# A change to a kernel

A Trainium2 kernel in raw Bass. Each change is traced through the code before it is run; then its result is given, and at the end why.

## The inputs

From the reference program:

~~~python
kernel_name = 'mk_metaformer_d2_conv_nhwc256_r4_8f92ba'
~~~

The reference program's inputs, by name, type and shape:

~~~text
x: float32 [4, 16, 16, 64]
L0_conv_Wq: float32 [64, 64]
L0_conv_Wk: float32 [64, 64]
L0_conv_Wv: float32 [64, 64]
L0_conv_w_lr: float32 [64]
L0_conv_w_forget: float32 [64]
L0_conv_w_eta: float32 [64]
L0_conv_w1_0: float32 [64, 128]
L0_conv_w2_0: float32 [128, 64]
L0_conv_w1_1: float32 [64, 128]
L0_conv_w2_1: float32 [128, 64]
L0_ffn_Wr: float32 [64, 8]
L0_ffn_br: float32 [8]
L0_ffn_ln_g: float32 [8, 64]
L0_ffn_ln_b: float32 [8, 64]
L0_ffn_W1: float32 [8, 64, 256]
L0_ffn_b1: float32 [8, 256]
L0_ffn_W2: float32 [8, 256, 64]
L0_ffn_b2: float32 [8, 64]
L1_conv_w1: float32 [1, 1, 64, 16]
L1_conv_b1: float32 [1, 1, 1, 16]
L1_conv_w2: float32 [3, 3, 64, 16]
L1_conv_b2: float32 [1, 1, 1, 16]
L1_conv_w3: float32 [1, 1, 64, 1]
L1_conv_b3: float32 [1, 1, 1, 1]
L1_ffn_U_i: float32 [64, 64]
L1_ffn_V_i: float32 [64, 64]
L1_ffn_b_i: float32 [64]
L1_ffn_U_f: float32 [64, 64]
L1_ffn_V_f: float32 [64, 64]
L1_ffn_b_f: float32 [64]
L1_ffn_U_c: float32 [64, 64]
L1_ffn_V_c: float32 [64, 64]
L1_ffn_b_c: float32 [64]
L1_ffn_U_o: float32 [64, 64]
L1_ffn_V_o: float32 [64, 64]
L1_ffn_b_o: float32 [64]
~~~

## The kernel

This version passes the check below. Parts that the changes do not touch are left out, as marked.

~~~python
from contextlib import ExitStack
import concourse.bass as bass
from concourse import mybir
import numpy as np
F32 = mybir.dt.float32
ALU = mybir.AluOpType
ACT = mybir.ActivationFunctionType
AX = mybir.AxisListType.X
B, T, C, D = 4, 16, 16, 64
DE = 128
NTOK = B * T * C
NT = NTOK // 128
E, H, HC = 8, 256, 2
W = 16
S = W * W
PADW = W + 2
KAPPA = 0.044715
RT2PI = float(np.sqrt(2.0 / np.pi))
CH = 16
FILL, FILL_N = 3, 512
LEAD = 6
AFTER = (8, 14, 10, 4, 0, 20, 4, 28)
BUSY = (10, 4, 4, 2, 2, 0, 5, 5, 4, 0, 4, 2)
MEM_UN = 4
TP = T + MEM_UN
def wide(ap, n):
    return bass.AP(ap.tensor, ap.offset, [*ap.ap, [0, n]])
def mid(ap, n):
    return bass.AP(ap.tensor, ap.offset, [ap.ap[0], [0, n], *ap.ap[1:]])
def build(nc, i_, out):
    with ExitStack() as ctx:
        def sb(name, shape):
            return ctx.enter_context(nc.sbuf_tensor(name, shape, F32))
        names = {}
        def sem(name):
            if name not in names:
                names[name] = ctx.enter_context(nc.semaphore(name))
            return names[name]
        bk = ctx.enter_context(nc.psum_tensor("bk", [128, 8, 512], F32))
        ident = sb("ident", [128, 128])
        wqkv = sb("wqkv", [128, 3 * D])
        wgate = sb("wgate", [128, 3])
        gaff = sb("gaff", [3, 2])
        gsel = sb("gsel", [3, 3, 128])
        memw = sb("memw", [128, 2 * DE])
        wr = sb("wr", [128, E])
        br = sb("br", [128, E])
        lng = sb("lng", [D, E])
        lnb = sb("lnb", [D + 1, E])
        w1 = sb("w1", [D + 1, E, H])
        w1g = sb("w1g", [128, E, H])
        w2 = sb("w2", [128, E, HC, D])
        b2 = sb("b2", [E, D])
        c1p = sb("c1p", [D + 1, 4, D + 1])
        c1last = sb("c1last", [D + 1, D + 1])
        cw = sb("cw", [128, 6, 9, 128])
        cb2 = sb("cb2", [128, 1])
        w3 = sb("w3", [128, D])
        b3 = sb("b3", [128, 1])
        lu = sb("lu", [D + 1, 3, D])
        lv = sb("lv", [D, 3, D])
        notfirst = sb("notfirst", [128, NT * E])
        xs = sb("xs", [128, NT, D])
        xc = sb("xc", [128, NT, D])
        bst = sb("bst", [128, NT, 6])
        mv = sb("mv", [128, NT, 2])
        xn = sb("xn", [128, NT, D])
        st = sb("st", [128, NT])
        rs = sb("rs", [128, NT])
        sd = sb("sd", [128, NT])
        nt = sb("nt", [128, 2 * NT])
        qkv2 = sb("qkv2", [128, NT, 2])
        xnT = sb("xnT", [128, NTOK])
        gS = sb("gS", [3, NTOK])
        gsum = sb("gsum", [3, B * T])
        glin = sb("glin", [3, B * T])
        gates = sb("gates", [128, 3, B, TP])
        lrtok = sb("lrtok", [128, TP])
        qksq = sb("qksq", [128, NT, 2 * D])
        qkr = sb("qkr", [128, NT, 2])
        KK = sb("KK", [128, NT, 2 * D])
        QV = sb("QV", [128, NT, 2 * D])
# ... lines 83 to 90 left out
        def part(base, n, k):
            return mem[:, base:base + n * k].rearrange("p (n k) -> p n k", n=n)
        WB = B * 2 * DE
        P = part(0, B, 2 * DE)
        M = part(WB, B, 2 * DE)
        Me = part(2 * WB, B, 2 * DE)
        Pf = part(3 * WB, B, 2 * DE)
        Q = part(4 * WB, B, 2 * DE)
# ... lines 99 to 119 left out
        FW = sb("FW", [128, 2 * DE])
# ... lines 121 to 123 left out
        XT = KK
        x2A = sb("x2A", [128, NTOK])
        t1T = sb("t1T", [128, NTOK])
        L = sb("L", [128, NT, E])
# ... lines 128 to 140 left out
        yT = [sb(f"yT{n}", [128, NTOK // 2]) for n in range(2)]
        fold = sb("fold", [128, D])
        pick3 = sb("pick3", [128, E])
        halves = QV[:, :, :].rearrange("p n c -> p (n c)")
        W3 = halves[:, 0:NTOK // 2].bitcast(mybir.dt.bfloat16)
        sel = halves[:, NTOK // 2:NTOK].bitcast(mybir.dt.bfloat16)
        rest = KK[:, :, :].rearrange("p n c -> p (n c)")
        c1a = sb("c1a", [D + 1, D + 1])
        c1b = sb("c1b", [D + 1, D + 1])
        xcT = x2A[0:D + 1]
        img = [sb(f"img{n}", [128, PADW, PADW]) for n in range(2)]
        zim = [sb(f"zim{n}", [128, PADW, PADW]) for n in range(2)]
        rz = [sb(f"rz{n}", [128, S]) for n in range(2)]
        sc0 = sb("sc0", [128, NT, D + 1])
        b3n = sb("b3n", [128, 1])
        A3 = part(3 * WB - NT * D, NT, D)
        scanned = part(3 * WB, NT, D + 1)
        prod = part(4 * WB, NT, D + 1)
        t3T = part(0, S, B)[0:D + 1]
        hist = part(S * B, S + 1, B)[0:D + 1]
        lvh = sb("lvh", [D + 1, 3, D])
        gp = sb("gp", [D, B, 3])
        og = sb("og", [D, B])
        cs = bk[0:D, 4, 0:6 * B].rearrange("p (n b k) -> p n b k", n=2, b=B)
        warm = sb("warm", [1, 2])
        idle = ctx.enter_context(nc.sbuf_tensor("idle", [128, 128 + FILL_N], mybir.dt.bfloat16))
        def inner(t):
            return t[:, 1:1 + W, 1:1 + W]
        block = ctx.enter_context(nc.Block())
        @block.sync
        def _(sp):
            sp.dma_start(xs[:, :, :], i_["x"]).then_inc(sem("ld_x"), 16)
            for dst, key, s in ((ident[:, :], "ident", "ld_id"), (wqkv[:, :], "wqkv", "ld_a"), (wgate[:, :], "wgate", "ld_a"),
                                (gaff[:, :], "gaff", "ld_g"), (gsel[:, :, :], "gsel", "ld_g"), (memw[:, :], "memw", "ld_m"),
                                (lng[:, :], "lng", "ld_w1"), (lnb[:, :], "lnb", "ld_w1"), (w1[:, :, :], "w1", "ld_w1"),
                                (w2[:, :, :, :], "w2", "ld_w2"), (b2[:, :], "b2", "ld_w2"),
                                (wr[D:128, :], "wr", "ld_r"), (br[:, :], "br", "ld_r"), (notfirst[:, :], "notfirst", "ld_r"),
                                (c1p[:, :, :], "c1p", "ld_c1"), (c1last[:, :], "c1last", "ld_c1"),
                                (w3[:, :], "w3", "ld_3"), (b3[:, :], "b3", "ld_3"), (cb2[:, :], "cb2", "ld_3"),
                                (lu[:, :, :], "lu", "ld_l"), (lv[:, :, :], "lv", "ld_l"),
                                (cw[:, :, :, :], "cw", "ld_cw")):
                sp.dma_start(dst, i_[key]).then_inc(sem(s), 16)
            sp.wait_ge(sem("x_done"), 1)
            sp.dma_start(out, xs[:, :, :]).then_inc(sem("stored"), 16)
            sp.wait_ge(sem("stored"), 16)
        @block.gpsimd
        def _(pool):
            nc.gpsimd.memset(idle[:, :], 0.0)
            nc.gpsimd.memset(xnT[:, :], 0.0).then_inc(sem("idle"), 1)
            for t in (*kcur, h1T, dT, dh1T):
                nc.gpsimd.memset(t[:, :, :], 0.0)
            nc.gpsimd.memset(M[:, :, :], 0.0)
            nc.gpsimd.memset(gates[:, :, :, :], 0.0)
            nc.gpsimd.memset(lrtok[:, :], 0.0)
            nc.gpsimd.memset(kk[:, :, S:], 0.0)
            nc.gpsimd.memset(vT[:, :, S:], 0.0)
            nc.gpsimd.memset(sc0[:, :, :], 0.0)
            nc.gpsimd.memset(gp[:, :, :], 0.0)
            for t in (*img, *zim):
                nc.gpsimd.memset(t[:, :, :], 0.0)
            nc.gpsimd.memset(qq[:, :], 0.0)
            nc.gpsimd.memset(warm[:, :], 0.0).then_inc(sem("cleared"), 1)
            def prefetch(t, n):
                nc.gpsimd.tensor_copy(kcur[n][:, :, 0:C], kview(kk, t))
                nc.gpsimd.tensor_copy(vcur[n][:, :, :], kview(vT, t))
                nc.gpsimd.tensor_copy(gcur[n][:, :, :], gates[:, :, :, bass.ds(t, 1)].rearrange("p g b o -> p g (b o)"))
                nc.gpsimd.tensor_copy(lrcur[n][:, :], lrtok[:, bass.ds(t, 1)]).then_inc(sem("pre"), 1)
            def kview(tile, t, lo=0):
                return tile[lo:128, :, bass.ds(t * C, C)]
            pool.wait_ge(sem("cleared"), 1)
            pool.wait_ge(sem("gates"), 5)
            pool.wait_ge(sem("kkT_a"), 2)
            pool.wait_ge(sem("kkT_v"), 2)
            prefetch(0, 0)
            with nc.gpsimd.Fori(0, T, MEM_UN) as i:
                for u in range(MEM_UN):
                    t = i + u
                    n = u % 2
                    pool.wait_ge(sem("pre"), t + 1)
                    pool.wait_ge(sem("m_new"), t + 1)
                    nc.gpsimd.tensor_tensor(Me[:, :, :], M[:, :, :], wide(gcur[n][:, 0, :], 2 * DE), ALU.mult)
                    nc.gpsimd.tensor_tensor(Pf[:, :, :], P[:, :, :], wide(gcur[n][:, 1, :], 2 * DE),
                                            ALU.mult).then_inc(sem("decayed"), 1)
                    pool.wait_ge(sem("decayed"), t + 1)
                    nc.gpsimd.tensor_tensor(Q[:, :, :], Pf[:, :, :], Me[:, :, :], ALU.add).then_inc(sem("Q"), 1)
                    prefetch(t + 1, 1 - n)
            pool.wait_ge(sem("pre"), T + 1)
            nc.gpsimd.memset(h1F[0:D, :], 0.0).then_inc(sem("h1F_zeros"), 1)
            nc.gpsimd.memset(w1g[:, :, :], 0.0)
            nc.gpsimd.memset(x2A[:, :], 0.0).then_inc(sem("zeros"), 1)
            pool.wait_ge(sem("zeros"), 1)
            pool.wait_ge(sem("ld_w1"), 48)
            nc.gpsimd.tensor_tensor(w1g[0:D, :, :], w1[0:D, :, :], wide(lng[:, :], H), ALU.mult).then_inc(sem("w1g"), 1)
            pool.wait_ge(sem("f_y"), 2)
            pool.wait_ge(sem("w1g"), 1)
            nc.gpsimd.memset(W3, 0.0).then_inc(sem("zeros3"), 1)
            nc.gpsimd.memset(hist[:, :, :], 0.0).then_inc(sem("h_zeros"), 1)
        @block.tensor
        def _(pe):
            up = ident[64:128, 64:128]
            def busy(count, bank):
                for _ in range(count):
                    nc.tensor.matmul(bk[:, bank, 0:512], idle[:, 0:128], idle[:, 128:128 + 512], start=True, stop=True)
            def keep_busy(place, bank):
                for _ in range(BUSY[place]):
                    nc.tensor.matmul(bk[:, bank, 0:256], idle[:, 0:128], idle[:, 128:128 + 256], start=True, stop=True)
            pe.wait_ge(sem("idle"), 1)
            busy(AFTER[2], 7)
            pe.wait_ge(sem("ld_id"), 16)
# ... lines 250 to 347 left out
                    def grad21(b):
                        r = slice(32 * b, 32 * b + C)
                        nc.tensor.matmul(bk[:, 4 + b, 192:256], g1tok[r, :], dtok[r, :], start=True, stop=True)
# ... lines 351 to 400 left out
            for n in range(NT):
                if n % 4 == 0:
                    pe.wait_ge(sem("f_g1"), n // 4 + 1)
                nc.tensor.matmul(bk[:, n // 4, (n % 4) * D:(n % 4 + 1) * D], g1F[:, n * 128:(n + 1) * 128], FW[:, DE + D:2 * DE],
                                 start=True, stop=False)
                ins = nc.tensor.matmul(bk[:, n // 4, (n % 4) * D:(n % 4 + 1) * D], h1F[:, n * 128:(n + 1) * 128], ident[:, 64:128],
                                       start=False, stop=True)
                if n % 4 == 3:
                    ins.then_inc(sem("f_y"), 1)
# ... lines 410 to 435 left out
            def up_proj(g):
                for c in range(HC):
                    k = g * HC + c
                    if k >= 4:
                        pe.wait_ge(sem("hT"), k - 3)
                    nc.tensor.matmul(bk[:, 4 + k % 4, :], w1g[:, g % E, c * 128:(c + 1) * 128],
                                     x2A[:, g // E * 512:(g // E + 1) * 512], start=True, stop=True).then_inc(sem("hid_ps"), 1)
            def spread(g):
                if g >= 2:
                    pe.wait_ge(sem("hw"), g - 1)
                nc.tensor.matmul(bk[:, g % 2, :], sel[:, g % E * 128:(g % E + 1) * 128], W3[:, g // E * 512:(g // E + 1) * 512],
                                 start=True, stop=True).then_inc(sem("spread"), 1)
            def down_proj(g):
                hf, e = g // E, g % E
                if e == 0:
                    nc.tensor.matmul(bk[0:D, 2 + hf, :], b2[:, :], W8T[:, hf * 512:(hf + 1) * 512], start=True, stop=False,
                                     skip_group_check=True)
                pe.wait_ge(sem("hw"), g + 1)
                for c in range(HC):
                    ins = nc.tensor.matmul(bk[c * D:(c + 1) * D, 2 + hf, :], w2[:, e, c, :], hT[:, e, c, :],
                                           start=(e == 0 and c == 1), stop=(e == E - 1), skip_group_check=True)
                ins.then_inc(sem("down"), 1)
            def back(hf):
                pe.wait_ge(sem("yT"), hf + 1)
                for j in range(4):
                    ins = nc.tensor.matmul(bk[:, 2 + hf, j * D:(j + 1) * D], yT[hf][:, j * 128:(j + 1) * 128], fold[:, :],
                                           start=True, stop=True)
                ins.then_inc(sem("back"), 1)
# ... lines 464 to 493 left out
            for g in range(2):
# ... lines 495 to 497 left out
                ins.then_inc(sem("c1out"), 1)
            def taps(bank, kind, src, first, last):
                for k in range(9):
                    ins = nc.tensor.matmul(bk[:, bank, 0:S], cw[:, kind, k, :], src[:, k // 3:k // 3 + W, k % 3:k % 3 + W],
                                           start=(first and k == 0), stop=(last and k == 8), skip_group_check=True)
                return ins
            busy(AFTER[6], 0)
            pe.wait_ge(sem("ld_cw"), 16)
            pe.wait_ge(sem("img"), 2)
            taps(0, 0, img[0], True, False)
            taps(0, 1, img[1], False, True).then_inc(sem("z_ps"), 1)
            taps(1, 3, img[1], True, False)
            pe.wait_ge(sem("z"), 1)
            taps(0, 2, zim[0], False, True).then_inc(sem("z_ps"), 1)
            pe.wait_ge(sem("z"), 2)
            taps(1, 4, zim[0], False, True).then_inc(sem("z_ps"), 1)
            pe.wait_ge(sem("z"), 3)
            taps(1, 5, zim[1], False, True).then_inc(sem("z_ps"), 1)
            for g in range(2):
                pe.wait_ge(sem("rz"), g + 1)
                for c in range(2):
                    ins = nc.tensor.transpose(bk[:, 2 + g, c * 128:(c + 1) * 128], rz[g][:, c * 128:(c + 1) * 128], ident[:, :])
                ins.then_inc(sem("A3_ps"), 1)
            busy(AFTER[7], 0)
            pe.wait_ge(sem("ln"), 3)
            for n in range(NT):
                ins = nc.tensor.transpose(bk[0:D, 4 + n // 4, (n % 4) * 128:(n % 4 + 1) * 128], xn[:, n, :], ident[:, :])
                if n % 4 == 3:
                    ins.then_inc(sem("t3T_ps"), 1)
            pe.wait_ge(sem("ld_l"), 32)
            pe.wait_ge(sem("t3T"), 3)
            gate_at = ((0, 0), (0, D), (1, 0))
            def inputs_part(chunk, g):
                k, row = gate_at[g]
                nc.tensor.matmul(bk[row:row + D, 2 * (chunk % 2) + k, 0:CH * B], lu[:, g, :], t3T[:, chunk * CH:(chunk + 1) * CH, :],
                                 start=True, stop=False, skip_group_check=True)
            def recurrent(s, g):
                k, row = gate_at[g]
                c = s % CH * B
                return nc.tensor.matmul(bk[row:row + D, 2 * (s // CH % 2) + k, c:c + B], lvh[:, g, :], hist[:, s, :],
                                        start=False, stop=True, skip_group_check=True)
            for g in range(3):
                inputs_part(0, g)
            pe.wait_ge(sem("h_zeros"), 1)
            for s in range(S):
                pe.wait_ge(sem("h_new"), s + 1)
                recurrent(s, 0)
                recurrent(s, 1).then_inc(sem("gates_ig"), 1)
                recurrent(s, 2).then_inc(sem("gate_o"), 1)
                fills = FILL
                if 2 <= s % CH < 5 and s // CH + 1 < S // CH:
                    inputs_part(s // CH + 1, s % CH - 2)
                    fills = max(fills - 1, 0)
                for _ in range(fills if s + 1 < S else 0):
                    nc.tensor.matmul(bk[0:D, 5, 0:FILL_N], idle[:, 0:D], idle[:, 128:128 + FILL_N], start=True, stop=True)
            pe.wait_ge(sem("h_new"), S + 1)
            for n in range(NT):
                b, c = n // 2, n % 2
                ins = nc.tensor.transpose(bk[:, 7, n * D:(n + 1) * D], hist[0:D, 1 + c * 128:1 + (c + 1) * 128, b], ident[0:D, 0:D])
            ins.then_inc(sem("hs_ps"), 1)
        @block.scalar
        def _(act):
            def table(f):
                nc.scalar.activation(warm[:, 0:1], warm[:, 1:2], f)
            def root(n):
                act.wait_ge(sem("var"), n)
                nc.scalar.activation(sd[:, :], rs[:, :], ACT.Sqrt).then_inc(sem("std"), 1)
            act.wait_ge(sem("cleared"), 1)
            table(ACT.Sqrt)
            root(1)
            for n in range(2):
                act.wait_ge(sem("xnT_ps"), n + 1)
                nc.scalar.copy(xnT[0:D, n * 512:(n + 1) * 512], bk[0:D, n, :]).then_inc(sem("xnT"), 1)
            act.wait_ge(sem("qkv_ps"), 4)
            qkv = bk[:, 4:8, 0:384].rearrange("p k (n c) -> p k n c", n=2)
# ... lines 573 to 578 left out
            for n in range(2):
                act.wait_ge(sem("glog"), n + 1)
                nc.scalar.activation(gS[:, n * 512:(n + 1) * 512], bk[0:3, 2 + n, :], ACT.Tanh, scale=0.5).then_inc(sem("gS"), 1)
            act.wait_ge(sem("kkT_ps"), 1)
            nc.scalar.copy(kk[:, 0:2, 0:S], bk[:, 0, :].rearrange("p (b s) -> p b s", b=2)).then_inc(sem("kkT_a"), 1)
# ... lines 584 to 586 left out
            def tokens(t):
                return t.rearrange("p (b c) -> p b c", b=B)[:, :, 0:C]
            with nc.scalar.Fori(0, T, MEM_UN) as i:
                for u in range(MEM_UN):
# ... lines 591 to 595 left out
                    act.wait_ge(sem("ktok_ps"), t1)
                    nc.scalar.activation(ktok[:, :], bk[:, 2, 448:448 + D], ACT.Copy, scale=lr).then_inc(sem("ktok"), 1)
                    act.wait_ge(sem("g0T_ps"), t1)
                    nc.scalar.copy(g0T[:, :, :], tokens(bk[:, 0, 0:128])).then_inc(sem("g0T"), 1)
                    act.wait_ge(sem("w11T_ps"), t1)
                    nc.scalar.copy(w11T[:, :, :].rearrange("p b e -> p (b e)"), bk[:, 3, 256:512]).then_inc(sem("w11T"), 1)
                    act.wait_ge(sem("a0u"), t1)
                    nc.scalar.activation(a0t[:, :], a0u[:, :], ACT.Tanh, scale=RT2PI * KAPPA).then_inc(sem("a0t"), 1)
                    act.wait_ge(sem("a0t"), t1)
                    nc.scalar.activation(a0s[:, :], a0t[:, :], ACT.Square).then_inc(sem("a0tq"), 1)
# ... lines 606 to 612 left out
                    act.wait_ge(sem("h1tok_ps"), t1)
                    nc.scalar.activation(h1tok[:, :], bk[:, 0, 128:128 + D], ACT.Copy, scale=lr).then_inc(sem("h1tok"), 1)
                    act.wait_ge(sem("a1u"), t1)
                    nc.scalar.activation(a1t[:, :], a1u[:, :], ACT.Tanh, scale=RT2PI * KAPPA).then_inc(sem("a1t"), 1)
                    act.wait_ge(sem("a1t"), t1)
                    nc.scalar.activation(a1s[:, :], a1t[:, :], ACT.Square).then_inc(sem("a1tq"), 1)
                    act.wait_ge(sem("w20T_ps"), t1)
                    nc.scalar.mul(w20T[64:128, :, :].rearrange("p b e -> p (b e)"), bk[0:D, 6, :], 0.5).then_inc(sem("w20T"), 1)
                    act.wait_ge(sem("dtok_ps"), t1)
                    nc.scalar.activation(dtok[:, :], bk[:, 0, 192:192 + D], ACT.Copy, scale=lr).then_inc(sem("dtok"), 1)
                    act.wait_ge(sem("da1T_ps"), t1)
                    nc.scalar.copy(da1T[:, :, :], tokens(bk[:, 1, 256:384])).then_inc(sem("da1T"), 1)
                    act.wait_ge(sem("dh1tok_ps"), t1)
                    nc.scalar.activation(dh1tok[:, :], bk[:, 0, 256:256 + D], ACT.Copy, scale=lr).then_inc(sem("dh1tok"), 1)
            for n in range(2):
                act.wait_ge(sem("f_a0"), n + 1)
# ... lines 629 to 646 left out
            def gelus(g):
                if g >= E:
                    act.wait_ge(sem("down"), g - E + 1)
                for c in range(HC):
                    act.wait_ge(sem("hid_ps"), g * HC + c + 1)
                    nc.scalar.activation(hT[:, g % E, c, :], bk[:, 4 + (g * HC + c) % 4, :], ACT.Gelu).then_inc(sem("hT"), 1)
            act.wait_ge(sem("md"), 1)
            nc.scalar.activation(p1[:, :], md[:, :], ACT.Tanh, scale=0.5).then_inc(sem("p12"), 1)
            for g in range(3):
                gelus(g)
# ... lines 657 to 661 left out
            table(ACT.Sqrt)
            root(4)
            for n in range(2):
                act.wait_ge(sem("xcT_ps"), n + 1)
                nc.scalar.copy(xcT[0:D, n * 512:(n + 1) * 512], bk[0:D, 4 + n, :]).then_inc(sem("xcT"), 1)
            for g in range(2):
                act.wait_ge(sem("c1out"), g + 1)
                nc.scalar.activation(inner(img[g]), bk[:, 2 + g, 0:S].rearrange("p (y x) -> p y x", x=W), ACT.Relu).then_inc(sem("img"), 1)
            act.wait_ge(sem("ld_3"), 48)
            act.wait_ge(sem("z"), 2)
            nc.scalar.activation(rz[0][:, :], bk[:, 0, 0:S], ACT.Relu, bias=cb2[:, 0:1]).then_inc(sem("rz"), 1)
            act.wait_ge(sem("z_ps"), 4)
            nc.scalar.activation(rz[1][:, :], bk[:, 1, 0:S], ACT.Relu, bias=cb2[:, 0:1]).then_inc(sem("rz"), 1)
            root(5)
            table(ACT.Tanh)
            act.wait_ge(sem("rec_init"), 1)
            for s in range(S):
                cols = slice(s % CH * B, (s % CH + 1) * B)
                bank = 2 * (s // CH % 2)
                act.wait_ge(sem("gates_ig"), s + 1)
                nc.scalar.activation(gp[:, :, 0:2], wide(bk[0:D, bank, cols], 2), ACT.Tanh)
                nc.scalar.activation(bk[0:D, 6, 1:3 * B:3], bk[D:2 * D, bank, cols], ACT.Tanh, scale=0.5).then_inc(sem("in_gate"), 1)
                act.wait_ge(sem("gate_o"), s + 1)
                nc.scalar.activation(og[:, :], bk[0:D, bank + 1, cols], ACT.Tanh, scale=0.5)
                act.wait_ge(sem("c_new"), s + 1)
                nc.scalar.activation(bk[0:D, 6, 16:16 + B], cs[:, s % 2, :, 2], ACT.Tanh, scale=0.5).then_inc(sem("tanh_c"), 1)
        @block.vector
        def _(dve):
            links, norms = [0], [0]
            def link(ins):
                links[0] += 1
                ins.then_inc(sem("dve"), 1)
                dve.wait_ge(sem("dve"), links[0])
            def newton(y, v, tmp):
                link(nc.vector.tensor_tensor(tmp, y, y, ALU.mult))
                link(nc.vector.scalar_tensor_tensor(tmp, tmp, -0.5, v, ALU.mult, ALU.mult))
                link(nc.vector.scalar_tensor_tensor(y, tmp, 1.5, y, ALU.add, ALU.mult))
            def rstd():
                norms[0] += 1
                dve.wait_ge(sem("std"), norms[0])
                link(nc.vector.reciprocal(sd[:, :], sd[:, :]))
                newton(sd[:, :], rs[:, :], nt[:, 0:NT])
            def norm(src, dst, eps, signal):
# ... lines 705 to 709 left out
                link(ins)
                nc.vector.tensor_scalar(rs[:, :], mv[:, :, 1], eps, None, ALU.add).then_inc(sem("var"), 1)
                nc.vector.tensor_tensor(xc[:, :, :], src, wide(mv[:, :, 0], D), ALU.subtract)
                rstd()
                ins = nc.vector.tensor_tensor(dst, xc[:, :, :], wide(sd[:, :], D), ALU.mult)
                if signal:
                    ins.then_inc(sem(signal), 1)
                return ins
            dve.wait_ge(sem("ld_x"), 16)
            norm(xs[:, :, :], xn[:, :, :], 1e-6, "ln")
# ... lines 720 to 722 left out
            link(nc.vector.tensor_reduce(qkr[:, :, :], qksq[:, :, :].rearrange("p n (a c) -> p n a c", a=2), AX, ALU.add))
            nc.vector.tensor_scalar(qkv2[:, :, :], qkr[:, :, :], 1e-24, None, ALU.max).then_inc(sem("qk_sq"), 1)
            dve.wait_ge(sem("qk_n"), 1)
            link(nc.vector.reciprocal(qkr[:, :, :], qkr[:, :, :]))
            newton(qkr[:, :, :], qkv2[:, :, :], nt[:, :].rearrange("p (n a) -> p n a", a=2))
            qkv = bk[:, 4:8, 0:384].rearrange("p k (n c) -> p k n c", n=2)
            def unit(dst, a):
                return nc.vector.tensor_tensor(dst.rearrange("p (k n) c -> p k n c", n=2), qkv[:, :, :, a * D:(a + 1) * D],
                                               wide(qkr[:, :, a].rearrange("p (k n) -> p k n", n=2), D), ALU.mult)
            unit(KK[:, :, 0:D], 1)
            unit(KK[:, :, D:2 * D], 1).then_inc(sem("KK"), 1)
# ... lines 734 to 798 left out
            link(nc.vector.tensor_tensor(FW[:, :], FW2[:, 0, :], FW2[:, 1, :], ALU.add))
            nc.vector.tensor_scalar(FW[:, :], FW[:, :], 1.0 / B, None, ALU.mult).then_inc(sem("FW"), 1)
            dve.wait_ge(sem("zeros"), 1)
            nc.vector.memset(x2A[D:D + 1, :], 1.0).then_inc(sem("x2A"), 1)
            dve.wait_ge(sem("ld_3"), 48)
            nc.vector.tensor_scalar(sc0[:, :, 1:D], mid(w3[:, 0:D - 1], NT), 1.0, None, ALU.add)
            for n in range(2):
                dve.wait_ge(sem("f_h1_ps"), n + 1)
                nc.vector.tensor_tensor(h1F[64:128, n * 512:(n + 1) * 512], bk[64:128, 4 + n, :], qq[0:D, n * 512:(n + 1) * 512],
                                        ALU.add).then_inc(sem("f_h1"), 1)
            for n in range(2):
# ... lines 810 to 812 left out
                link(ins)
            link(norm(xs[:, :, :], XT[:, :, D:2 * D], 1e-5, None))
            link(nc.vector.tensor_tensor(st[:, :], sd[:, :], sd[:, :], ALU.mult))
            link(nc.vector.tensor_tensor(rs[:, :], mv[:, :, 1], st[:, :], ALU.mult))
            nc.vector.tensor_scalar(rs[:, :], rs[:, :], 1e-5, None, ALU.add).then_inc(sem("var"), 1)
            rstd()
            nc.vector.tensor_tensor(XT[:, :, 0:D], XT[:, :, D:2 * D], wide(sd[:, :], D), ALU.mult).then_inc(sem("XT"), 1)
            for n in range(2):
                dve.wait_ge(sem("XT_ps"), n + 1)
# ... lines 822 to 824 left out
            def first_max(src, m, pick):
                link(nc.vector.tensor_reduce(m[:, :], src[:, :, :], AX, ALU.max))
                link(nc.vector.tensor_tensor(eq[:, :, :], src[:, :, :], wide(m[:, :], E), ALU.is_equal))
                flat = "p n e -> p (n e)"
                link(nc.vector.tensor_tensor_scan(cum[:, :, :].rearrange(flat), notfirst[:, :], eq[:, :, :].rearrange(flat),
                                                  0.0, ALU.mult, ALU.add))
                link(nc.vector.scalar_tensor_tensor(pick[:, :, :], cum[:, :, :], 1.0, eq[:, :, :], ALU.is_equal, ALU.mult))
            first_max(L, m1, pick1)
            link(nc.vector.scalar_tensor_tensor(L2[:, :, :], pick1[:, :, :], -3.0e38, L[:, :, :], ALU.mult, ALU.add))
            first_max(L2, m2, pick2)
            nc.vector.tensor_tensor(md[:, :], m1[:, :], m2[:, :], ALU.subtract).then_inc(sem("md"), 1)
            dve.wait_ge(sem("p12"), 1)
            nc.vector.tensor_scalar(p2[:, :], p1[:, :], -0.5, 0.5, ALU.mult, ALU.add)
            link(nc.vector.tensor_scalar(p1[:, :], p1[:, :], 0.5, 0.5, ALU.mult, ALU.add))
            link(nc.vector.tensor_tensor(pick1[:, :, :], pick1[:, :, :], wide(p1[:, :], E), ALU.mult))
            link(nc.vector.tensor_tensor(pick2[:, :, :], pick2[:, :, :], wide(p2[:, :], E), ALU.mult))
            nc.vector.tensor_tensor(W8[:, :, :], pick1[:, :, :], pick2[:, :, :], ALU.add).then_inc(sem("W8"), 1)
            nc.vector.tensor_tensor(fold[:, :], ident[:, 0:D], ident[:, D:2 * D], ALU.add)
            link(nc.vector.tensor_tensor(pick3[:, :], ident[:, 0:E], ident[:, 32:32 + E], ALU.add))
            link(nc.vector.tensor_tensor(pick3[:, :], pick3[:, :], ident[:, 64:64 + E], ALU.add))
            nc.vector.tensor_copy(sel.rearrange("p (e m) -> p e m", e=E), wide(pick3[:, :], 128)).then_inc(sem("sel"), 1)
            nc.vector.memset(t3T[D:D + 1, :, :], 1.0).then_inc(sem("t3T"), 1)
            dve.wait_ge(sem("ld_l"), 32)
            nc.vector.memset(lvh[D:D + 1, :, :], 0.0)
            nc.vector.tensor_scalar(lvh[0:D, :, :], lv[:, :, :], 0.5, None, ALU.mult)
            dve.wait_ge(sem("ld_3"), 48)
            nc.vector.tensor_scalar(b3n[:, :], b3[:, :], -1.0, None, ALU.mult)
            dve.wait_ge(sem("zeros3"), 1)
            def split(n):
                cols = slice(n * 512, (n + 1) * 512)
                dve.wait_ge(sem("W8T"), n + 1)
                link(nc.vector.tensor_copy(W3[0:E, cols], W8T[:, cols]))
                link(nc.vector.tensor_tensor(rest[32:32 + E, cols], W8T[:, cols], W3[0:E, cols], ALU.subtract))
                link(nc.vector.tensor_copy(W3[32:32 + E, cols], rest[32:32 + E, cols]))
                nc.vector.tensor_tensor(W3[64:64 + E, cols], rest[32:32 + E, cols], W3[32:32 + E, cols],
                                        ALU.subtract).then_inc(sem("W3"), 1)
            split(0)
            def add_back(hf):
                dve.wait_ge(sem("back"), hf + 1)
                link(nc.vector.tensor_tensor(xs[:, 4 * hf:4 * hf + 4, :], xs[:, 4 * hf:4 * hf + 4, :],
                                             bk[:, 2 + hf, 0:4 * D].rearrange("p (n d) -> p n d", n=4), ALU.add))
            for g in range(2 * E):
                dve.wait_ge(sem("hT"), (g + 1) * HC)
                dve.wait_ge(sem("spread"), g + 1)
                nc.vector.tensor_tensor(hT[:, g % E, :, :], hT[:, g % E, :, :], mid(bk[:, g % 2, :], HC), ALU.mult).then_inc(sem("hw"), 1)
                if g == 1:
# ... lines 871 to 880 left out
            nc.vector.tensor_tensor(xs[:, :, :], xs[:, :, :], xn[:, :, :], ALU.add)
            for k, (need, bank) in enumerate(((1, 0), (2, 0), (3, 1))):
                dve.wait_ge(sem("z_ps"), need)
                nc.vector.tensor_scalar(inner(zim[bank]), bk[:, bank, 0:S].rearrange("p (y x) -> p y x", x=W), cb2[:, 0:1], None,
                                        ALU.add).then_inc(sem("z"), 1)
            for g in range(2):
                dve.wait_ge(sem("A3_ps"), g + 1)
                for c in range(2):
                    ins = nc.vector.tensor_copy(A3[:, c::2, 32 * g:32 * g + 32],
                                                bk[:, 2 + g, c * 128:(c + 1) * 128].rearrange("p (q o) -> p q o", q=B))
                link(ins)
            link(nc.vector.tensor_tensor(prod[:, :, 1:D + 1], A3[:, :, :], mid(w3[:, :], NT), ALU.mult))
            link(nc.vector.tensor_reduce(st[:, :], prod[:, :, 1:D + 1], AX, ALU.add))
            link(nc.vector.tensor_scalar(prod[:, :, 0:1], wide(st[:, :], 1), -1.0, b3n[:, 0:1], ALU.mult, ALU.add))
            link(nc.vector.tensor_tensor_scan(scanned[:, :, :].rearrange("p n d -> p (n d)"), sc0[:, :, :].rearrange("p n d -> p (n d)"),
                                              prod[:, :, :].rearrange("p n d -> p (n d)"), 0.0, ALU.mult, ALU.subtract))
            link(nc.vector.tensor_tensor(xs[:, :, :], xs[:, :, :], scanned[:, :, 0:D], ALU.add))
            norm(xs[:, :, :], xn[:, :, :], 1e-5, "ln")
            for n in range(2):
                dve.wait_ge(sem("t3T_ps"), n + 1)
                for c in range(2):
                    ins = nc.vector.tensor_copy(
                        t3T[0:D, c * 128:(c + 1) * 128, 2 * n:2 * n + 2].rearrange("p s b -> p b s"),
                        bk[0:D, 4 + n, :].rearrange("p (b c s) -> p b c s", b=2, c=2)[:, :, c, :])
                ins.then_inc(sem("t3T"), 1)
            link(nc.vector.memset(bk[0:D, 6, 0:32], 0.0))
            nc.vector.memset(bk[0:D, 6, 2:3 * B:3], 1.0).then_inc(sem("rec_init"), 1)
            nc.vector.memset(og[:, :], 0.0).then_inc(sem("h_new"), 1)
            flat3 = "p b k -> p (b k)"
            for s in range(S):
                c_t = cs[:, s % 2, :, :]
                dve.wait_ge(sem("in_gate"), s + 1)
                if s:
                    dve.wait_ge(sem("hc"), s)
                nc.vector.tensor_tensor_scan(c_t.rearrange(flat3), bk[0:D, 6, 0:3 * B], gp[:, :, :].rearrange(flat3),
                                             0.0, ALU.mult, ALU.add).then_inc(sem("c_new"), 1)
                dve.wait_ge(sem("tanh_c"), s + 1)
                nc.vector.scalar_tensor_tensor(hist[0:D, s + 1, :], og[:, :], 1.0, bk[0:D, 6, 16:16 + B],
                                               ALU.add, ALU.mult).then_inc(sem("h_new"), 1)
                if s + 1 < S:
                    dve.wait_ge(sem("h_new"), s + 2)
                    nc.vector.scalar_tensor_tensor(gp[:, :, 2], hist[0:D, s + 1, :], 0.5, c_t[:, :, 2], ALU.mult,
                                                   ALU.mult).then_inc(sem("hc"), 1)
            dve.wait_ge(sem("hs_ps"), 1)
            nc.vector.scalar_tensor_tensor(xs[:, :, :], bk[:, 7, :].rearrange("p (n d) -> p n d", n=NT), 0.5, xs[:, :, :],
                                           ALU.mult, ALU.add).then_inc(sem("x_done"), 1)
def layouts(a):
    f = np.float32
    x = np.asarray(a["x"], f)
    o = {"x": np.ascontiguousarray(x.reshape(NT, 128, D).transpose(1, 0, 2))}
    o["ident"] = np.eye(128, dtype=f)
    pad = ((0, 128 - D), (0, 0))
    o["wqkv"] = np.pad(np.concatenate([a["L0_conv_Wq"], a["L0_conv_Wk"], a["L0_conv_Wv"]], axis=1), pad)
    o["wgate"] = np.pad(np.stack([a["L0_conv_w_eta"], a["L0_conv_w_forget"], a["L0_conv_w_lr"]], axis=1), pad)
    lr = -0.1 * 2.0 / (C * D)
    o["gaff"] = np.array([[0.5 / C, 0.5], [-0.5 / C, 0.5], [lr * 0.5 / C, lr * 0.5]], f)
    o["gsel"] = np.repeat(np.eye(3, dtype=f)[:, :, None], 128, axis=2)
    o["memw"] = np.concatenate([np.concatenate([a["L0_conv_w1_0"], a["L0_conv_w1_1"]], axis=0),
                                a["L0_conv_w2_0"], a["L0_conv_w2_1"]], axis=1)
    o["wr"] = np.asarray(a["L0_ffn_Wr"])
    o["br"] = np.repeat(np.asarray(a["L0_ffn_br"])[None, :], 128, axis=0)
    o["lng"] = np.asarray(a["L0_ffn_ln_g"]).T
    o["lnb"] = np.concatenate([np.asarray(a["L0_ffn_ln_b"]).T, np.ones((1, E), f)], axis=0)
    o["w1"] = np.concatenate([np.asarray(a["L0_ffn_W1"]).transpose(1, 0, 2), np.asarray(a["L0_ffn_b1"])[None]], axis=0)
    o["w2"] = np.asarray(a["L0_ffn_W2"]).reshape(E, HC, 128, D).transpose(2, 0, 1, 3)
    o["b2"] = np.asarray(a["L0_ffn_b2"])
    nf = np.ones((128, NT, E), f)
    nf[:, :, 0] = 0.0
    o["notfirst"] = nf.reshape(128, NT * E)
    w1, b1 = np.asarray(a["L1_conv_w1"])[0, 0], np.asarray(a["L1_conv_b1"])[0, 0, 0]
    ps = np.zeros((4, D + 1, D + 1), f)
    for g in range(4):
        ps[g] = np.eye(D + 1, dtype=f)
        ps[g][:, 16 * g:16 * g + 16] = np.concatenate([w1, b1[None, :]], axis=0)
    o["c1p"] = ps.transpose(2, 0, 1)
    o["c1last"] = ps[3]
    w2 = np.asarray(a["L1_conv_w2"]).reshape(9, D, 16).transpose(1, 0, 2)
    cw = np.zeros((6, B, 32, 9, B, 2, 16), f)
    for q in range(B):
        lo, hi = w2[0:32], w2[32:64]
        cw[0, q, :, :, q, 0] = lo
        cw[0, q, 16:, :, q, 1] = lo[16:]
        cw[1, q, :, :, q, 0] = hi
        cw[1, q, :, :, q, 1] = hi
        cw[2, q, :16, :, q, 1] = lo[:16]
        cw[3, q, :, :, q, 0] = hi
        cw[3, q, 16:, :, q, 1] = hi[16:]
        cw[4, q, :, :, q, 0] = lo
        cw[4, q, :, :, q, 1] = lo
        cw[5, q, :16, :, q, 1] = hi[:16]
    o["cw"] = cw.reshape(6, 128, 9, 128).transpose(1, 0, 2, 3)
    o["cb2"] = np.tile(np.asarray(a["L1_conv_b2"]).reshape(16), 8)[:, None]
    o["w3"] = np.repeat(np.asarray(a["L1_conv_w3"]).reshape(1, D), 128, axis=0)
    o["b3"] = np.repeat(np.asarray(a["L1_conv_b3"]).reshape(1, 1), 128, axis=0)
    o["lu"] = np.stack([np.concatenate([a["L1_ffn_U_" + g], np.asarray(a["L1_ffn_b_" + g])[None]], axis=0) for g in "cio"], axis=1)
    o["lv"] = np.stack([np.asarray(a["L1_ffn_V_" + g]) for g in "cio"], axis=1)
    return {k: np.ascontiguousarray(v) for k, v in o.items()}
def kernel(**inputs):
    import concourse.bacc as _bacc
    from concourse.bass_utils import run_bass_kernel_spmd as _run
    nc = _bacc.Bacc("TRN2", target_bir_lowering=False, num_devices=1)
    arrays, aps = {}, {}
    for name, v in layouts(inputs).items():
        arrays[f"in_{name}"] = v
        aps[name] = nc.dram_tensor(f"in_{name}", v.shape, mybir.dt.from_np(v.dtype), kind="ExternalInput").ap()
    out = nc.dram_tensor("out", (128, NT, D), F32, kind="ExternalOutput").ap()
    build(nc, aps, out)
    r = _run(nc, [arrays], core_ids=[0])
    got = r.results[0]["out"]
    return np.ascontiguousarray(got.transpose(1, 0, 2)).reshape(B, T, C, D)
~~~

## The check

Each version is built for the chip and then run in the instruction-level simulator with its race detector on. The run must end, and the outputs must be finite and agree with the reference within bounds. A version can fail by a data race, a semaphore race, a deadlock, NaN or inf, wrong values, a read of memory that it has not written, or a refusal by the build. The simulator fills memory that was never written with NaN and refuses most reads of bytes that still belong to an earlier tile.

## Change 1, to the kernel above

~~~diff
--- before.py
+++ after.py
@@ -57,8 +57,8 @@
         cb2 = sb("cb2", [128, 1])
         w3 = sb("w3", [128, D])
         b3 = sb("b3", [128, 1])
-        lu = sb("lu", [D + 1, 3, D])
-        lv = sb("lv", [D, 3, D])
+        lu = sb("lu", [D + 1, 4, D])
+        lv = sb("lv", [D, 4, D])
         notfirst = sb("notfirst", [128, NT * E])
         xs = sb("xs", [128, NT, D])
         xc = sb("xc", [128, NT, D])
@@ -158,8 +158,8 @@
         prod = part(4 * WB, NT, D + 1)
         t3T = part(0, S, B)[0:D + 1]
         hist = part(S * B, S + 1, B)[0:D + 1]
-        lvh = sb("lvh", [D + 1, 3, D])
-        gp = sb("gp", [D, B, 3])
+        lvh = sb("lvh", [D + 1, 4, D])
+        gi = sb("gi", [128, 16])
         og = sb("og", [D, B])
         cs = bk[0:D, 4, 0:6 * B].rearrange("p (n b k) -> p n b k", n=2, b=B)
         warm = sb("warm", [1, 2])
@@ -195,7 +195,6 @@
             nc.gpsimd.memset(kk[:, :, S:], 0.0)
             nc.gpsimd.memset(vT[:, :, S:], 0.0)
             nc.gpsimd.memset(sc0[:, :, :], 0.0)
-            nc.gpsimd.memset(gp[:, :, :], 0.0)
             for t in (*img, *zim):
                 nc.gpsimd.memset(t[:, :, :], 0.0)
             nc.gpsimd.memset(qq[:, :], 0.0)
@@ -526,30 +525,26 @@
                     ins.then_inc(sem("t3T_ps"), 1)
             pe.wait_ge(sem("ld_l"), 32)
             pe.wait_ge(sem("t3T"), 3)
-            gate_at = ((0, 0), (0, D), (1, 0))
-            def inputs_part(chunk, g):
-                k, row = gate_at[g]
-                nc.tensor.matmul(bk[row:row + D, 2 * (chunk % 2) + k, 0:CH * B], lu[:, g, :], t3T[:, chunk * CH:(chunk + 1) * CH, :],
-                                 start=True, stop=False, skip_group_check=True)
-            def recurrent(s, g):
-                k, row = gate_at[g]
+            def inputs_part(chunk, k):
+                nc.tensor.matmul(bk[:, 2 * (chunk % 2) + k, 0:CH * B], lu[:, 2 * k:2 * k + 2, :].rearrange("p a c -> p (a c)"),
+                                 t3T[:, chunk * CH:(chunk + 1) * CH, :], start=True, stop=False, skip_group_check=True)
+            def recurrent(s, k):
                 c = s % CH * B
-                return nc.tensor.matmul(bk[row:row + D, 2 * (s // CH % 2) + k, c:c + B], lvh[:, g, :], hist[:, s, :],
-                                        start=False, stop=True, skip_group_check=True)
-            for g in range(3):
-                inputs_part(0, g)
+                return nc.tensor.matmul(bk[:, 2 * (s // CH % 2) + k, c:c + B], lvh[:, 2 * k:2 * k + 2, :].rearrange("p a c -> p (a c)"),
+                                        hist[:, s, :], start=False, stop=True, skip_group_check=True)
+            for k in range(2):
+                inputs_part(0, k)
             pe.wait_ge(sem("h_zeros"), 1)
             for s in range(S):
                 pe.wait_ge(sem("h_new"), s + 1)
-                recurrent(s, 0)
-                recurrent(s, 1).then_inc(sem("gates_ig"), 1)
-                recurrent(s, 2).then_inc(sem("gate_o"), 1)
+                recurrent(s, 0).then_inc(sem("gates_ig"), 1)
+                recurrent(s, 1).then_inc(sem("gate_o"), 1)
                 fills = FILL
-                if 2 <= s % CH < 5 and s // CH + 1 < S // CH:
-                    inputs_part(s // CH + 1, s % CH - 2)
-                    fills = max(fills - 1, 0)
+                if s % CH in (4, 10) and s // CH + 1 < S // CH:
+                    inputs_part(s // CH + 1, s % CH // 10)
+                    fills = FILL - 1
                 for _ in range(fills if s + 1 < S else 0):
-                    nc.tensor.matmul(bk[0:D, 5, 0:FILL_N], idle[:, 0:D], idle[:, 128:128 + FILL_N], start=True, stop=True)
+                    nc.tensor.matmul(bk[:, 5, 0:FILL_N], idle[:, 0:128], idle[:, 128:128 + FILL_N], start=True, stop=True)
             pe.wait_ge(sem("h_new"), S + 1)
             for n in range(NT):
                 b, c = n // 2, n % 2
@@ -679,8 +674,7 @@
                 cols = slice(s % CH * B, (s % CH + 1) * B)
                 bank = 2 * (s // CH % 2)
                 act.wait_ge(sem("gates_ig"), s + 1)
-                nc.scalar.activation(gp[:, :, 0:2], wide(bk[0:D, bank, cols], 2), ACT.Tanh)
-                nc.scalar.activation(bk[0:D, 6, 1:3 * B:3], bk[D:2 * D, bank, cols], ACT.Tanh, scale=0.5).then_inc(sem("in_gate"), 1)
+                nc.scalar.activation(gi[:, 2:2 + 3 * B:3], bk[:, bank, cols], ACT.Tanh).then_inc(sem("in_gate"), 1)
                 act.wait_ge(sem("gate_o"), s + 1)
                 nc.scalar.activation(og[:, :], bk[0:D, bank + 1, cols], ACT.Tanh, scale=0.5)
                 act.wait_ge(sem("c_new"), s + 1)
@@ -846,7 +840,9 @@
             nc.vector.memset(t3T[D:D + 1, :, :], 1.0).then_inc(sem("t3T"), 1)
             dve.wait_ge(sem("ld_l"), 32)
             nc.vector.memset(lvh[D:D + 1, :, :], 0.0)
-            nc.vector.tensor_scalar(lvh[0:D, :, :], lv[:, :, :], 0.5, None, ALU.mult)
+            link(nc.vector.tensor_scalar(lvh[0:D, :, :], lv[:, :, :], 0.5, None, ALU.mult))
+            nc.vector.tensor_scalar(lvh[0:D, 1, :], lv[:, 1, :], 0.25, None, ALU.mult)
+            nc.vector.tensor_scalar(lu[:, 1, :], lu[:, 1, :], 0.5, None, ALU.mult)
             dve.wait_ge(sem("ld_3"), 48)
             nc.vector.tensor_scalar(b3n[:, :], b3[:, :], -1.0, None, ALU.mult)
             dve.wait_ge(sem("zeros3"), 1)
@@ -903,23 +899,24 @@
                         t3T[0:D, c * 128:(c + 1) * 128, 2 * n:2 * n + 2].rearrange("p s b -> p b s"),
                         bk[0:D, 4 + n, :].rearrange("p (b c s) -> p b c s", b=2, c=2)[:, :, c, :])
                 ins.then_inc(sem("t3T"), 1)
-            link(nc.vector.memset(bk[0:D, 6, 0:32], 0.0))
-            nc.vector.memset(bk[0:D, 6, 2:3 * B:3], 1.0).then_inc(sem("rec_init"), 1)
+            link(nc.vector.memset(gi[:, :], 0.0))
+            nc.vector.memset(gi[0:D, 1:1 + 3 * B:3], 1.0)
+            link(nc.vector.memset(gi[D:2 * D, 3:3 + 3 * B:3], 1.0))
+            nc.vector.memset(bk[0:D, 6, 0:32], 0.0).then_inc(sem("rec_init"), 1)
             nc.vector.memset(og[:, :], 0.0).then_inc(sem("h_new"), 1)
-            flat3 = "p b k -> p (b k)"
             for s in range(S):
                 c_t = cs[:, s % 2, :, :]
                 dve.wait_ge(sem("in_gate"), s + 1)
                 if s:
                     dve.wait_ge(sem("hc"), s)
-                nc.vector.tensor_tensor_scan(c_t.rearrange(flat3), bk[0:D, 6, 0:3 * B], gp[:, :, :].rearrange(flat3),
+                nc.vector.tensor_tensor_scan(c_t.rearrange("p b k -> p (b k)"), gi[0:D, 0:3 * B], gi[D:2 * D, 2:2 + 3 * B],
                                              0.0, ALU.mult, ALU.add).then_inc(sem("c_new"), 1)
                 dve.wait_ge(sem("tanh_c"), s + 1)
                 nc.vector.scalar_tensor_tensor(hist[0:D, s + 1, :], og[:, :], 1.0, bk[0:D, 6, 16:16 + B],
                                                ALU.add, ALU.mult).then_inc(sem("h_new"), 1)
                 if s + 1 < S:
                     dve.wait_ge(sem("h_new"), s + 2)
-                    nc.vector.scalar_tensor_tensor(gp[:, :, 2], hist[0:D, s + 1, :], 0.5, c_t[:, :, 2], ALU.mult,
+                    nc.vector.scalar_tensor_tensor(gi[D:2 * D, 4:4 + 3 * B:3], hist[0:D, s + 1, :], 0.5, c_t[:, :, 2], ALU.mult,
                                                    ALU.mult).then_inc(sem("hc"), 1)
             dve.wait_ge(sem("hs_ps"), 1)
             nc.vector.scalar_tensor_tensor(xs[:, :, :], bk[:, 7, :].rearrange("p (n d) -> p n d", n=NT), 0.5, xs[:, :, :],
@@ -972,8 +969,8 @@
     o["cb2"] = np.tile(np.asarray(a["L1_conv_b2"]).reshape(16), 8)[:, None]
     o["w3"] = np.repeat(np.asarray(a["L1_conv_w3"]).reshape(1, D), 128, axis=0)
     o["b3"] = np.repeat(np.asarray(a["L1_conv_b3"]).reshape(1, 1), 128, axis=0)
-    o["lu"] = np.stack([np.concatenate([a["L1_ffn_U_" + g], np.asarray(a["L1_ffn_b_" + g])[None]], axis=0) for g in "cio"], axis=1)
-    o["lv"] = np.stack([np.asarray(a["L1_ffn_V_" + g]) for g in "cio"], axis=1)
+    o["lu"] = np.stack([np.concatenate([a["L1_ffn_U_" + g], np.asarray(a["L1_ffn_b_" + g])[None]], axis=0) for g in "cioo"], axis=1)
+    o["lv"] = np.stack([np.asarray(a["L1_ffn_V_" + g]) for g in "cioo"], axis=1)
     return {k: np.ascontiguousarray(v) for k, v in o.items()}
 def kernel(**inputs):
     import concourse.bacc as _bacc
~~~

### Trace

1. Hunks in order.
   - `lu`, `lv` and `lvh` grow from 3 to 4 gates.
   - `gp` [64, 4, 3] goes and `gi` [128, 16] comes. The Pool memset of `gp` goes.
   - PE: `inputs_part` and `recurrent` now write 128 rows for a gate pair k, in banks 0 to 3. The chunk prefetch moves to s % 16 of 4 and 10. Filler matmuls write all rows of bank 5.
   - ACT: one Tanh from 128 PSUM rows into strided `gi`, signalling `in_gate`.
   - DVE setup: extra scaling of `lvh` and `lu`, and new `gi` memsets.
   - DVE loop: the scan reads two halves of `gi`, and the feedback writes `gi[D:2*D, 4:4 + 3 * B:3]`.
   - Host: "cioo" instead of "cio".

2. Shapes of the weights. Host `lu` is [65, 4, 64] and `lv` is [64, 4, 64], matching the tiles. For k=0, `lu[:, 0:2, :]` flattens to [65, 128]: gate c feeds rows 0-63 and gate i rows 64-127. For k=1 both halves are o, and ACT reads only `bk[0:D, bank + 1, cols]`. Moving `t3T` is [65, 16, 4], 64 columns, inside a bank. Row D of `hist` is zeroed by Pool and row D of `lvh` by the DVE memset, so no NaN enters there.

3. Scaling. The old code took tanh of the i gate with `scale=0.5`; the new Tanh has no scale. Does i still get its half? `lvh` i becomes 0.25·lv, which is half of the old 0.5·lv. `lu[:, 1, :]` is halved over all 65 rows, bias included. The c gate keeps its factors. The values agree.

4. Order of that setup. `link(...)` completes the full 0.5 write of `lvh` before the 0.25 rewrite, so that same-engine WAW is ordered. The `lu` rewrite follows `dve.wait_ge(sem("ld_l"), 32)`, which covers both loads. PE reads both tiles only after `pe.wait_ge(sem("t3T"), 3)`. The second and third increments come from copies far later on DVE, after linked instructions, so the scaled weights precede the reads.

5. Scan arithmetic, for b=0. Data0 is `gi[0:D, 0:12]`: column 0 is 0, column 1 is 1, column 2 is tanh(c). Data1 is `gi[D:2*D, 2:14]`: column 2 is tanh(i/2), column 3 is 1, column 4 is feedback.
   - The states are ti, then ti + 1, then tc·(1 + ti) + feedback.
   - The old scan gave tc, tc·ti + tc, then that plus feedback: the same third value.
   - For b=3, data0 uses columns 9, 10, 11 and data1 uses 11, 12, 13. Slice 4:16:3 names 4, 7, 10, 13, and 3:15:3 names 3, 6, 9, 12. All are within 16, and the first memset fills everything.

6. Are the ones and zeros of `gi` in place? The whole memset is linked, then the lower ones are written, then the upper ones are linked. `rec_init` follows, and ACT waits on it before its first write to columns 2, 5, 8, 11. The lower ones have no signal of their own, but DVE is FIFO, and the later linked memset and the `in_gate` wait stand before the scan.

7. Cross-step hazards on `gi`. ACT at s+1 waits `gates_ig` s+2, which needs `h_new` s+2. That comes from the hist write of step s, after `tanh_c`, after the scan of s. So the scan has read columns 2, 5, 8, 11 before ACT rewrites them. The feedback of s may overlap that ACT write in time, but its upper columns 4, 7, 10, 13 share no byte with 2, 5, 8, 11. Scan s+1 waits both `in_gate` s+2 and `hc` s+1.

8. PSUM banks.
   - At s=4 PE writes bank 2 and at s=10 bank 3. At s=20 it writes bank 0, whose last ACT read was step 15, ordered through `h_new`. The last prefetch comes at s=234, since s // 16 + 1 < 16 stops it in the final chunk.
   - ACT reads bank 0 while PE writes bank 1 for the o pair: different banks.
   - DVE writes `cs` in bank 4, filler goes to bank 5, tanh_c to bank 6. Filler's upper rows collide with no reader, the transposes in bank 5 having been copied before `t3T` reached 3.
   - `start=True` clears the bank's bits over all four quadrants. The recurrent matmuls add once to each 4-column slice. Accumulation holds.

9. Initial use of banks 0 and 1: PE waited `rz` 2, so ACT's reads of both are over, and `z` 3 covers DVE's. The removed Pool memset carried no increment; `cleared` hangs on `warm`. Growth is under 1 KiB per partition, and the full total cannot be formed from the printed lines.

10. Operand rules for the new scan. Before, data0 was `bk[0:D, 6, 0:3 * B]` in PSUM and data1 was `gp` in SBUF. Now `gi[0:D, 0:3 * B]` starts at partition 0 and `gi[D:2*D, 2:2 + 3 * B]` at partition 64, both SBUF. The Trainium skill's VectorE page states that the compiler back end compares the start partitions of SBUF inputs of `tensor_tensor_scan`, among other ops, and refuses the instruction with NCC_IBIR297 when they differ. This instruction is exactly that: 0 against 64.

11. Could it hang instead, if built? The page's hang needs a later Vector instruction with no wait on the scan. Here `dve.wait_ge(sem("tanh_c"), s + 1)` follows, and `tanh_c` depends on `c_new`, the scan's own increment. That closes the hang, but does not alter the operand rule. The feedback op reads `hist` in SBUF and `c_t` in PSUM, one SBUF input only, so it is outside the comparison.

12. Other printed DVE ops with two SBUF inputs keep equal starts. For example, `rest[32:32 + E, cols]` is paired with `W3[32:32 + E, cols]`. The passing version therefore shows no printed precedent for unequal starts.

13. Weighing. Arithmetic, ordering, banks and bounds all trace clean. One fault stands: the scan's two SBUF inputs at partitions 0 and 64, which would be met at the build before any run. The doubt is whether this build applies that comparison; if it does not, the `tanh_c` wait keeps the scan safe and the version would pass. The forecast is a refusal by the build.

Verdict before the run: the build refuses it (chance of passing: 40 in 100).

### Result

The version passed the check. It also gave the right result on a Trainium2 chip.

## Why change 1 passed

A near version failed with a data race:

~~~text
RaceCondition: Single-core race (core 0)
WRITE(lvh) without proper synchronization with prior op WRITE(lvh) which is DVE instruction #384, but this WRITE is only synchronized with DVE instructions through #380.
Prior Instruction I-4932 : DVE TensorScalarPtr out=[dt.float32@lvh_set:[[256, 64], [1, 256]]] in=[dt.float32@lv_set:[[256, 64], [1, 256]], 0.5] op0=AluOpType.mult reverse0=False op1=AluOpType.bypass reverse1=False apply_transpose=False is_tensor_scalar_addr=False is_scalar_tensor_tensor=False is_tensor_tensor_scan=False negate_second_output=False 
[cut]
~~~

From that version to this one:

~~~diff
--- before.py
+++ after.py
@@ -841,5 +841,5 @@
             dve.wait_ge(sem("ld_l"), 32)
             nc.vector.memset(lvh[D:D + 1, :, :], 0.0)
-            nc.vector.tensor_scalar(lvh[0:D, :, :], lv[:, :, :], 0.5, None, ALU.mult)
+            link(nc.vector.tensor_scalar(lvh[0:D, :, :], lv[:, :, :], 0.5, None, ALU.mult))
             nc.vector.tensor_scalar(lvh[0:D, 1, :], lv[:, 1, :], 0.25, None, ALU.mult)
             nc.vector.tensor_scalar(lu[:, 1, :], lu[:, 1, :], 0.5, None, ALU.mult)
~~~

The easiest place to break is the DVE setup of `lvh`. The change writes it in two steps: 0.5·lv over all four gates, then `lvh[0:D, 1, :]` again from `lv[:, 1, :]` with 0.25. The second lies inside the first, so the i gate is right only if the first write has finished. `link(nc.vector.tensor_scalar(lvh[0:D, :, :], lv[:, :, :], 0.5, None, ALU.mult))` increments `dve` and waits for it before the rewrite issues.

The near version lacks only that `link`. Its message names a WRITE of `lvh` after a prior WRITE, the TensorScalarPtr with `0.5` over `[[256, 64], [1, 256]]`, DVE instruction #384, with synchronization only through #380. The later write is cut off; likely it is the 0.25 rewrite, the next printed write of `lvh`. The rule comes from the message: program order on DVE alone does not order overlapping writes. Before the change `lvh[0:D]` was written once, so nothing needed protection.

The scan's inputs at partitions 0 and 64 built, simulated and ran correctly on the chip. By the VectorE page's model, the hang needs a later Vector instruction with no wait on the scan. `dve.wait_ge(sem("tanh_c"), s + 1)` follows at once, and `tanh_c` depends on the scan's `c_new`.

The trace in hindsight. Step 10 went wrong. It quoted `gi[0:D, 0:3 * B]` and `gi[D:2*D, 2:2 + 3 * B]`, noted starts 0 and 64, and took the VectorE page's NCC_IBIR297 refusal as a rule of this build. The page attributes that comparison to the compiler back end; that the check's build, `_bacc.Bacc("TRN2", target_bir_lowering=False, num_devices=1)`, applies it was assumed. The result contradicts that for this build.

The same page also describes what such an instruction does on the chip and when it hangs, so it treats it as runnable. Step 11 applied that test correctly and found the wait that closes it; that settles the hang and leaves only the refusal, which nothing printed shows this build to apply. Step 13 named the doubt yet still ranked refusal first.

Step 4 closed the real risk with the right line, `link(...)`, and the near version confirms it. Recounting steps 5, 7 and 8 gives the same columns, semaphore values and last prefetch at s=234. The trace named no second fault.

To carry over. When a setup write becomes a broad write plus a partial rewrite on DVE, check for a semaphore wait between the two. When a scan's two SBUF inputs move to different start quadrants, check for a wait on it before the next Vector instruction.
